# A change to a kernel

A Trainium2 kernel in raw Bass. Each change is traced through the code before it is run; then its result is given, and at the end why.

## The inputs

From the reference program:

~~~python
kernel_name = 'mk_xattn_ffn_d4_seqx_r8_f45ad8'
~~~

The reference program's inputs, by name, type and shape:

~~~text
x: float32 [4, 256, 128]
ctx_1024: float32 [4, 256, 128]
_lenS2: int32 [4]
mask_BxS2_bf1: bool [4, 256]
mask_1x1xSxS2_if1: int32 [1, 1, 256, 256]
L0_xattn_W_q: float32 [128, 128]
L0_xattn_W_k: float32 [128, 128]
L0_xattn_W_v: float32 [128, 128]
L0_xattn_W_o: float32 [128, 128]
L0_ffn_shared_w1: float32 [512, 128]
L0_ffn_shared_b1: float32 [512]
L0_ffn_shared_w2: float32 [128, 512]
L0_ffn_shared_b2: float32 [128]
L0_ffn_router_w: float32 [8, 128]
L0_ffn_router_b: float32 [8]
L0_ffn_spec_w1: float32 [8, 512, 128]
L0_ffn_spec_b1: float32 [8, 512]
L0_ffn_spec_w2: float32 [8, 128, 512]
L0_ffn_spec_b2: float32 [8, 128]
L1_xattn_wq: float32 [128, 128, 8]
L1_xattn_wk: float32 [128, 128, 8]
L1_xattn_wv: float32 [128, 128, 8]
L1_xattn_bu: float32 [128, 8]
L1_xattn_bv: float32 [128, 8]
L1_xattn_wo: float32 [128, 8, 128]
L1_xattn_pos_w: float32 [128, 128]
L1_ffn_g1: float32 [128]
L1_ffn_be1: float32 [128]
L1_ffn_mix_w: float32 [128, 128]
L1_ffn_mix_b: float32 [128]
L1_ffn_g2: float32 [128]
L1_ffn_be2: float32 [128]
L1_ffn_router_w: float32 [128, 8]
L1_ffn_w1: float32 [8, 128, 512]
L1_ffn_b1: float32 [8, 512]
L1_ffn_w2: float32 [8, 512, 128]
L1_ffn_b2: float32 [8, 128]
L2_xattn_w_q: float32 [128, 128]
L2_xattn_w_k: float32 [128, 128]
L2_xattn_w_v: float32 [128, 128]
L2_xattn_w_o: float32 [128, 128]
L2_ffn_Wr: float32 [128, 8]
L2_ffn_W1: float32 [8, 128, 512]
L2_ffn_W2: float32 [8, 512, 128]
L3_xattn_Wq: float32 [128, 128]
L3_xattn_bq: float32 [128]
L3_xattn_Wk: float32 [128, 128]
L3_xattn_bk: float32 [128]
L3_xattn_Wv: float32 [128, 128]
L3_xattn_bv: float32 [128]
L3_xattn_Wo: float32 [128, 128]
L3_xattn_bo: float32 [128]
L3_ffn_wr: float32 [128, 8]
L3_ffn_br: float32 [8]
L3_ffn_w1: float32 [8, 128, 512]
L3_ffn_b1: float32 [8, 512]
L3_ffn_w2: float32 [8, 512, 128]
L3_ffn_b2: float32 [8, 128]
~~~

## The kernel

This version passes the check below. Parts that the changes do not touch are left out, as marked.

~~~python
import concourse.bass as bass
from concourse import mybir
from contextlib import ExitStack
B, S, D = 4, 256, 128
TOK = B * S
NT = TOK // 128
F, E = 512, 8
FC = F // 128
H1 = 8
BH1 = B * H1
POS = 128
WIN = 2 * S - 1
LN_EPS = 1e-5
BIG_NEG = -float(2 ** 30)
L0_NEG = -float(2 ** 32)
L1_NEG = -3.0e38
NARROW = {"a0": (8, 16, 0.25), "a2": (16, 8, float(8 ** -0.5)), "a3": (16, 8, 1.0)}
LAYER_OF = {"a0": 0, "a2": 1, "a3": 2}
PAIRS = ((0, 0), (0, 1), (1, 0), (1, 1), (0, 2), (2, 0))
MASK_ROW = 96
ROWS = {"a0": 128, "a2": 96, "a3": 96}
FFN = {"f0": (9, 2), "f1": (8, 2), "f2": (8, 2), "f3": (8, 1)}
def build(nc, A, out):
# ... lines 24 to 26 left out
    ctx = ExitStack()
    with ctx:
        def sb(name, shape, dt=fp32):
            return ctx.enter_context(nc.sbuf_tensor(name, shape, dt))
        made = {}
        def sem(name):
            if name not in made:
                made[name] = ctx.enter_context(nc.semaphore(name.replace(".", "_")))
            return made[name]
        narrow = {k: B * h for k, (h, _, _) in NARROW.items()}
        COUNTS = {n: [("a0", c("a0")), ("a2", c("a2")), ("a3", c("a3"))] for n, c in {
            **dict.fromkeys(("k", "kt", "v", "va", "q", "qt", "qp"), lambda k: 2), "kp": lambda k: 1,
            **dict.fromkeys(("S", "nm", "e", "T", "pv"), lambda k: narrow[k]),
            "pte": lambda k: narrow[k] - narrow[k] // 4, "pta": lambda k: narrow[k] // 4,
            **dict.fromkeys(("oe", "ot", "att"), lambda k: narrow[k] // 4),
            **dict.fromkeys(("attT", "ate", "out"), lambda k: B)}.items()}
# ... lines 43 to 48 left out
        norms = halves(("a0", "f0", "a1")) + inner(("f1", "f1b", "f1c")) + halves(("a2", "f2", "a3", "f3"))
        COUNTS |= {"mv": [(k, 1) for k in norms], "rstd": [(k, 1) for k in norms], "xn": [(k, 4) for k in norms]}
        turns = halves(("ctx", "a0", "f0", "a1")) + inner(("f1", "f1n")) + halves(("a2", "f2", "a3", "f3"))
        COUNTS |= {n: [(k, 1) for k in turns] for n in ("tr", "nT")}
        COUNTS["x"] = [("a0", B), ("a1", NT), ("a2", B), ("a3", B)]
        def at(key, name, v):
            base = 0
            for k, total in COUNTS[name]:
                if k == key:
                    assert 0 < v <= total, (key, name, v)
                    return sem(name), base + v
                base += total
# ... lines 61 to 69 left out
        x = sb("x_res", [128, NT, D])
        xn = place("xn", 0, [128, NT, D])
        xm = sb("xm", [128, NT, D])
        nT = [place("nT0", 4096, [128, TOK]), sb("nT1", [128, TOK])]
        cx = sb("cx", [128, NT, D])
        cT = sb("cT", [128, TOK])
        W = sb("W", [128, 9, 2 * F])
        aw = sb("aw", [128, 12, D])
        big = sb("big", [128, 18432])
        late = sb("late", [128, 8192])
        P = [place(f"P{i}", 8192 + 2048 * i, [128, 2, S]) for i in range(2)]
        PTs = [place(f"PTs{i}", 12288 + 2048 * i, [128, 2, S]) for i in range(2)]
# ... lines 82 to 89 left out
        QT = sb("QT", [128, TOK])
        KT = sb("KT", [128, TOK])
        Os = [sb("Os0", [128, S]), sb("Os1", [128, S])]
        att = [sb("att0", [128, 2, D]), sb("att1", [128, 2, D])]
        attT = [sb("attT0", [128, S]), sb("attT1", [128, S])]
        rc = sb("rc", [128, 2, 4])
        madd2 = sb("madd2", [128, 2, S], bf16)
        leni = sb("leni", [128, B], i32)
        lenf = sb("lenf", [128, B])
        qpos = sb("qpos", [128, NT])
        qmask = sb("qmask", [128, NT])
        m1u = sb("m1u", [128, 2 * B], u8)
        m1f = sb("m1f", [128, 2 * B])
        m1bh = sb("m1bh", [128, 2, BH1])
        qkb = sb("qkb", [128, 2])
        rows = sb("rows", [128, 7, D])
# ... lines 106 to 108 left out
        b2 = sb("b2", [9, 3, D])
        mixw = sb("mixw", [128, D])
# ... lines 111 to 116 left out
        bub = sb("bub", [128, 2, H1])
        bst = sb("bst", [128, 2, H1])
        r1 = sb("r1", [128, 4])
        r2 = sb("r2", [128, 4])
        keyrow = big[:, 17920:18176]
        combT = KT[0:9, :]
        m2i = xm[:, 0:4, :].rearrange("p t d -> p (t d)").bitcast(i32).rearrange("p (t k) -> p t k", t=2)
        cmp_a, cmp_b = (QT[:, 512 * i:512 * (i + 1)].rearrange("p (t e f) -> p t e f", t=NT, e=E) for i in range(2))
        Qs, Ks = (big[:, 8192 * i:8192 * (i + 1)].bitcast(bf16).rearrange("p (h t) -> p h t", h=16) for i in range(2))
        parts = big[:, 16384:17920].bitcast(bf16).rearrange("p (c t) -> p c t", c=3)
        T1 = big[:, 0:4096].rearrange("p (q n) -> p q n", n=BH1)
        Q1 = [big[:, 4096 + 2048 * i:6144 + 2048 * i].bitcast(bf16).rearrange("p (q n) -> p q n", n=BH1)
              for i in range(3)]
        ST = big[:, 10240:18432].rearrange("p (c n q) -> p c n q", c=2, n=BH1)
        Va = late[:, 0:4096].rearrange("p (t h w) -> p t h w", t=NT, w=32)
        hid = [late[:, 4096 + 2048 * i:6144 + 2048 * i].rearrange("p (c t) -> p c t", c=FC) for i in range(2)]
        PTs.append(late[:, 4096:4608].rearrange("p (c q) -> p c q", c=2))
        wide = late[:, :].rearrange("p (w h m) -> p w h m", w=8, h=H1)
        WQT, WKT, WVT, WO = (wide[:, i] for i in range(4))
        AQK, CVO = WQT, WVT
        WQ = xm
        QF = late[:, 7168:8192].rearrange("p (s t) -> p s t", s=2)
        PWf = QT
        PW = [KT[:, 256 * i:256 * (i + 1)].bitcast(bf16) for i in range(3)]
        QR = [Os[i][:, :] for i in range(2)]
        GT = [att[i][:, 0, :] for i in range(2)]
        nL, nH = (place(n, 4096 * i, [128, TOK], fp32r) for i, n in enumerate(("nL", "nH")))
        wH, wL = ([place(f"{n}{i}", o + 2048 * i, [128, F], fp32r) for i in range(2)] for n, o in (("wH", 8192), ("wL", 12288)))
        scratch = nc.dram_tensor("parts_scratch", [2, 128, 3, TOK], bf16, kind="Internal").ap()
        bank = [ctx.enter_context(nc.psum_tensor(f"bank{i}", [128, 512], fp32)) for i in range(8)]
        M = [6, 7]
        PVB = [4, 5, M[1]]
        def bank_of(name, usual):
            return 7 if name in ("f1.0", "f1n.0") else M[usual]
# ... lines 151 to 157 stand in the diff
        KV_STEP = {"f1": 8, "f2": 5}
        def bias_step(key, hf):
            return 5 if (key, hf) == ("f1", 0) else 3
        AFTER = dict(zip(ORDER, ORDER[1:]))
        SLOTLOAD = {"f0": 1, "f1": 2, "f2": 3, "f3": 4}
        def x_ready(eng, key, hf=1):
            n = len(ORDER) if key == "out" else ORDER.index(key)
            if n == 0:
                eng.wait_ge(sem("ld.x"), 16)
            elif ORDER[n - 1] in FFN:
                eng.wait_ge(*at(ORDER[n - 1], "acc", (hf + 1) * FFN[ORDER[n - 1]][0]))
            elif ORDER[n - 1] == "a1":
# ... lines 170 to 181 stand in the diff
                    sp.wait_ge(*at(prev, "down", FFN[prev][0] + e + 1))
                sp.dma_start(W[:, e, 0:F], A[f"{key}.w1"][e]).then_inc(sem(f"w.slot{e}"), 16)
                sp.dma_start(W[:, e, F:2 * F].rearrange("p (c d) -> p c d", c=FC),
# ... lines 185 to 191 stand in the diff
                     (rw[:, :, :], A["rw"].rearrange("l d e -> d l e")),
                     (b1[:, 0, :], A["f0.b1"]),
                     (b1[:, 1, 0:8 * FC], A["f1.b1"]),
                     (b1[:, 2, 0:8 * FC], A["f3.b1"]),
                     (b2[:, 0, :], A["f0.b2"]), (b2[0:8, 1, :], A["f1.b2"]), (b2[0:8, 2, :], A["f3.b2"]),
                     (mixw[:, :], A["mixw"]),
# ... lines 198 to 204 stand in the diff
                cols = slice(0, TOK) if half is None else slice(512 * half, 512 * (half + 1))
                dst = (Qs, Ks)[side]
                if side:
                    sp.wait_ge(*at(key, "kp", 1))
# ... lines 209 to 215 stand in the diff
                sp.dma_start(scratch[side, :, :, cols], parts[:, :, cols]).then_inc(sem("st.w"), 16)
                sp.wait_ge(sem("st.w"), done)
                src = scratch[side].rearrange("(h i) c t -> i h c t", i=d)
                for r, pair in enumerate(PAIRS):
# ... lines 220 to 225 stand in the diff
                expert("f0", e)
            sp.wait_ge(*at("a0", "pv", narrow["a0"]))
            sp.wait_ge(sem("c.masks"), 1)
            for i, n in enumerate(("wqT", "wkT", "wvT", "wo")):
                sp.dma_start(wide[:, i], A[f"a1.{n}"]).then_inc(sem("ld.wide"), 16)
            sp.dma_start(WQ[:, :, :], A["a1.wq"]).then_inc(sem("ld.wide"), 16)
            sp.wait_ge(*at("f0", "comb", 2))
            sp.dma_start(PWf[:, 0:WIN], A["a1.pos"]).then_inc(sem("ld.pos"), 16)
            for e in range(8):
                expert("f1", e)
            for key, nxt in (("a2", "f2"), ("a3", "f3")):
                stack(key, 1)
                for e in range(8):
                    if e == 4:
                        stack(key, 0, 0)
                    expert(nxt, e)
                stack(key, 0, 1)
            x_ready(sp, "out")
            sp.dma_start(out.rearrange("(t p) d -> p t d", p=128), x[:, :, :]).then_inc(sem("stored"), 16)
            sp.wait_ge(sem("stored"), 16)
        @block.gpsimd
        def _(pool):
            chain = [0]
            def link(ins):
                chain[0] += 1
                ins.then_inc(sem("pool.chain"), 1)
                pool.wait_ge(sem("pool.chain"), chain[0])
            link(pool.memset(ident[:, :], 0.0))
            link(pool.affine_select(out=ident[:, :], in_=ident[:, :], compare_op=ALU.not_equal, fill=1.0, base=0,
                                    pattern=[[-1, 128]], channel_multiplier=1))
# ... lines 256 to 265 stand in the diff
            pool.affine_select(out=lowert[:, :, :], in_=lowert[:, :, :], compare_op=ALU.is_gt, fill=0.0, base=0,
                               pattern=[[1, E], [-1, E]], channel_multiplier=0).then_inc(sem("c.rest"), 1)
            pool.wait_ge(sem("c.rest"), 1)
            link(pool.memset(comb[:, :, :], 1.0))
            pool.memset(Va[:, :, :, :], 0.0).then_inc(sem("c.Va"), 1)
            def layer_norm_rstd(name):
                ts = slice(4 * int(name[-1]), 4 * int(name[-1]) + 4)
                pool.wait_ge(*at(name, "mv", 1))
                link(pool.tensor_scalar(rstd[:, ts], mv[:, ts, 1], LN_EPS, None, ALU.add))
                pool.tensor_tensor(rstd[:, ts], rstd[:, ts], half[:, ts], ALU.pow).then_inc(sem("rstd"), 1)
                pool.wait_ge(*at(name, "rstd", 1))
            for name in norms:
                layer_norm_rstd(name)
                if name == "f1c.1":
# ... lines 280 to 286 stand in the diff
            v = nc.vector
            def link(ins):
                chain[0] += 1
                ins.then_inc(sem("dve.chain"), 1)
                dve.wait_ge(sem("dve.chain"), chain[0])
            def norm_stats(key, hf, src):
                n = norms.index(f"{key}.{hf}")
                if n:
                    dve.wait_ge(*at(norms[n - 1], "xn", 4))
                for t in range(4 * hf, 4 * hf + 4):
                    ins = v.bn_stats(stats[:, t, :], src[:, t, :])
                link(ins)
                for t in range(4 * hf, 4 * hf + 4):
                    ins = v.bn_aggr(mv[:, t, :], stats[:, t, :])
                ins.then_inc(sem("mv"), 1)
            def norm_apply(key, hf, src, dst):
                dve.wait_ge(*at(f"{key}.{hf}", "rstd", 1))
                for t in range(4 * hf, 4 * hf + 4):
                    v.tensor_scalar(dst[:, t, :], src[:, t, :], mv[:, t, 0:1], rstd[:, t:t + 1],
                                    ALU.subtract, ALU.mult).then_inc(sem("xn"), 1)
            def query_parts(key, hf):
                dve.wait_ge(sem("st.w"), 16 * (3 * LAYER_OF[key] + 1))
                dve.wait_ge(*at(key, "qt", hf + 1))
# ... lines 310 to 334 stand in the diff
                link(v.tensor_tensor(f, f, p0, ALU.subtract))
                link(v.tensor_copy(p1, f))
                v.tensor_tensor(p2, f, p1, ALU.subtract).then_inc(sem(done), 1)
            def keys_parts(key):
                n = LAYER_OF[key]
                dve.wait_ge(*at(key, "kt", 2))
                if n:
                    dve.wait_ge(sem("st.w"), 16 * 3 * n)
# ... lines 343 to 349 stand in the diff
                    dve.wait_ge(*at(key, "v", c + 1))
                    src = bank[M[c]][:, :].rearrange("p (t h w) -> p t h w", t=4, w=d)
                    dst = Vk[:, 4 * c:4 * c + 4, :, 0:d]
                    for t in range(4):
                        if key == "a3":
                            ins = v.tensor_tensor(dst[:, t], src[:, t], rows[:, 5, :].rearrange("p (h w) -> p h w", w=d), ALU.add)
                        else:
                            ins = v.tensor_copy(dst[:, t], src[:, t])
                    ins.then_inc(sem("va"), 1)
            def attention(key):
                H, d, _ = NARROW[key]
# ... lines 361 to 372 stand in the diff
                def evacuate(i):
                    dve.wait_ge(*at(key, "T", i + 1))
                    if i >= 3:
                        dve.wait_ge(*at(key, "pv", i - 2))
                    v.tensor_copy(PTs[i % 3][:, :, :], bank[2 + i % 2][:, :].rearrange("p (c q) -> p c q", c=2))\
                        .then_inc(sem("pte"), 1)
                def normalise(g):
                    b, j = g // G, g % G
                    src = bank[PVB[g % 3]][:, 256:512].rearrange("p (t h w) -> p t h w", t=2, w=32)
                    dve.wait_ge(*at(key, "ot", g + 1))
                    if g:
                        dve.wait_ge(*at(key, "att", g))
                    link(v.reciprocal(rc[:, :, :], src[:, :, :, d]))
                    if key == "a0":
                        link(v.tensor_tensor(rc[:, :, :], rc[:, :, :],
                                             qmask[:, 2 * b:2 * b + 2].unsqueeze(2).broadcast_to([128, 2, 4]), ALU.mult))
                    for t in range(2):
                        if t == 0 and b >= 2 and j == 0:
                            dve.wait_ge(*at(key, "attT", b - 1))
                        ins = v.tensor_tensor(att[b % 2][:, t, 4 * d * j:4 * d * (j + 1)].rearrange("p (h w) -> p h w", w=d),
                                              src[:, t, :, 0:d], rc[:, t, :].unsqueeze(2).broadcast_to([128, 4, d]), ALU.mult)
                    ins.then_inc(sem("att"), 1)
                def residual(b):
                    dve.wait_ge(*at(key, "out", b + 1))
                    xs = x[:, 2 * b:2 * b + 2, :]
                    ins = v.tensor_tensor(xs, xs, bank[M[0]][:, 0:256].rearrange("p (t d) -> p t d", t=2), ALU.add)
                    if key == "a3":
# ... lines 400 to 402 left out
                for i in range(n + 17):
                    if i < n:
                        dve.wait_ge(*at(key, "S", i + 1))
# ... lines 406 to 411 left out
                    if i >= H + 12 and (i - H - 12) % H == 0 and (i - H - 12) // H < B:
# ... lines 413 to 425 left out
            def split_input(key, hf):
# ... lines 427 to 429 left out
                v.tensor_tensor(nL[:, cols], nT[1][:, cols], nH[:, cols].bitcast(fp32), ALU.subtract).then_inc(sem("np"), 1)
            def split_weights(key, u):
# ... lines 432 to 441 left out
                v.tensor_tensor(wL[u % 2][:, :], W[:, e, 0:F], wH[u % 2][:, :].bitcast(fp32), ALU.subtract).then_inc(sem("wp"), 1)
            def router(key, hf):
# ... lines 444 to 451 left out
                if key in ("f0", "f3"):
                    r = int(key == "f3")
                    v.tensor_tensor(lgh, src, rb[:, r:r + 1, :].broadcast_to([128, 4, E]), ALU.add).then_inc(sem("lgc"), 1)
# ... lines 455 to 457 left out
                if keep == 2:
                    link(v.tensor_reduce(tmaxh, lgh, AX.X, ALU.max))
                    v.tensor_tensor(exh, lgh, tmaxh.unsqueeze(2).broadcast_to([128, 4, E]), ALU.subtract).then_inc(sem("d"), 1)
                other = lgh.unsqueeze(2).broadcast_to([128, 4, E, E])
                own = lgh.unsqueeze(3).broadcast_to([128, 4, E, E])
                v.tensor_tensor(ca, other, own, ALU.is_gt)
                link(v.tensor_tensor(cb, other, own, ALU.is_equal))
                link(v.tensor_tensor(cb, cb, lowert[:, :, :].unsqueeze(1).broadcast_to([128, 4, E, E]), ALU.mult))
                link(v.tensor_tensor(ca, ca, cb, ALU.add))
                link(v.tensor_reduce(selh, ca, AX.X, ALU.add))
                if keep == 1:
                    v.tensor_scalar(combh, selh, float(keep), None, ALU.is_lt).then_inc(sem("comb"), 1)
                    return
                link(v.tensor_scalar(selh, selh, float(keep), None, ALU.is_lt))
# ... lines 472 to 474 left out
                link(v.tensor_tensor(selh, selh, exh, ALU.mult))
# ... lines 476 to 478 left out
                v.tensor_tensor(combh, selh, tsumh.unsqueeze(2).broadcast_to([128, 4, E]), ALU.mult).then_inc(sem("comb"), 1)
            def position_windows():
                dve.wait_ge(sem("ld.pos"), 16)
# ... lines 482 to 484 left out
                link(v.tensor_tensor(res, pw, PW[0][:, 0:WIN], ALU.subtract))
                link(v.tensor_copy(PW[1][:, 0:WIN], res))
                v.tensor_tensor(PW[2][:, 0:WIN], res, PW[1][:, 0:WIN], ALU.subtract).then_inc(sem("a1.pw"), 1)
            def ffn(key):
# ... lines 489 to 500 left out
                for u in range(2 * nE):
# ... lines 502 to 516 left out
                    for i in range(4):
                        t = 4 * hf + i
                        ins = v.scalar_tensor_tensor(x[:, t, :], bank[4 + u % 2][:, 128 * i:128 * (i + 1)], comb[:, t, e:e + 1],
                                                     x[:, t, :], ALU.mult, ALU.add)
# ... lines 521 to 529 left out
                    if u == KV_STEP.get(key, 99) + 1:
                        keys_parts(NEXT[key])
                    if u == KV_STEP.get(key, 99) + 2:
                        values(NEXT[key])
# ... lines 534 to 540 left out
            def wide_attention():
# ... lines 542 to 544 left out
                for qh in range(2):
                    for h in range(H1):
                        k = qh * H1 + h
                        dve.wait_ge(sem("a1.qf"), k + 1)
                        parts = [q.rearrange("p q (b h) -> p b q h", h=H1)[:, :, :, h] for q in Q1]
                        qs = QF[:, k % 2, :].rearrange("p (b q) -> p b q", b=B)
                        rs = P[k % 2][:, :, :].rearrange("p c (b q) -> p (c b) q", q=128)
                        link(v.tensor_tensor(rs, qs, parts[0], ALU.subtract))
                        link(v.tensor_copy(parts[1], rs))
                        v.tensor_tensor(parts[2], rs, parts[1], ALU.subtract).then_inc(sem("a1.q"), 1)
                    for u in range(16):
                        n = qh * 16 + u
                        qb, c = divmod(u, 2)
                        dve.wait_ge(sem("a1.S"), n + 1)
                        if u == 0 and qh:
                            dve.wait_ge(sem("a1.T0"), 32)
                        v.tensor_tensor(ST[:, c, :, 16 * qb:16 * qb + 16].rearrange("p n q -> p q n"),
                                        bank[n % 4][:, :].rearrange("p (q n) -> p q n", n=BH1),
                                        m1bh[:, c:c + 1, :].broadcast_to([128, 16, BH1]), ALU.add).then_inc(sem("a1.st"), 1)
                    def head_max(i):
                        dve.wait_ge(sem("a1.T0"), i + 1)
                        v.tensor_reduce(r1[:, i % 4:i % 4 + 1], bank[i % 2][:, 0:256], AX.X, ALU.max, negate=True)\
                            .then_inc(sem("a1.nm"), 1)
                    def head_scale(i):
# ... lines 569 to 571 left out
                        v.tensor_scalar(p, p, r2[:, i % 4:i % 4 + 1], None, ALU.mult).then_inc(sem("a1.p"), 1)
# ... lines 573 to 578 left out
                    for i in range(32 + 5):
# ... lines 580 to 585 left out
                        if i >= 11 + 1 and (i - 12) % 8 == 0 and (i - 12) // 8 < B:
# ... lines 587 to 592 left out
            def inner_layer(hf, stage):
# ... lines 594 to 601 left out
                elif stage == 2:
                    norm_apply("f1b", hf, xn, xm)
                    dve.wait_ge(*at(f"f1b.{hf}", "xn", 4))
                    link(v.tensor_tensor(xm[:, ts, :], xm[:, ts, :], row(0, 4), ALU.mult))
# ... lines 606 to 616 left out
                elif stage == 4:
                    norm_apply("f1c", hf, xm, xn)
                    dve.wait_ge(*at(f"f1c.{hf}", "xn", 4))
                    link(v.tensor_tensor(xn[:, ts, :], xn[:, ts, :], row(3, 4), ALU.mult))
                    v.tensor_tensor(xn[:, ts, :], xn[:, ts, :], row(4, 4), ALU.add).then_inc(sem("f1.n2"), 1)
            for key in ORDER:
                if key in NARROW:
                    attention(key)
                elif key == "a1":
                    wide_attention()
                else:
                    ffn(key)
        @block.scalar
        def _(act):
            a = nc.scalar
            def copy_T(key, hf, dst):
                act.wait_ge(*at(f"{key}.{hf}", "tr", 1))
                a.activation(dst[:, 512 * hf:512 * (hf + 1)], bank[bank_of(f"{key}.{hf}", hf if key == "ctx" else 0)][:, :], ACT.Copy).then_inc(sem("nT"), 1)
            def queries(key, hf):
                scale = NARROW[key][2]
                act.wait_ge(*at(key, "q", hf + 1))
                qt = QT[:, 512 * hf:512 * (hf + 1)]
                if key == "a3":
                    ins = a.activation(qt, bank[M[1 - hf]][:, :], ACT.Identity, bias=qkb[:, 0:1])
                else:
                    ins = a.activation(qt, bank[M[1 - hf]][:, :], ACT.Copy, scale=scale)
                ins.then_inc(sem("qt"), 1)
            def router(key, hf):
                if FFN[key][1] == 2:
                    act.wait_ge(*at(key, "d", hf + 1))
                    exh = ex[:, 4 * hf:4 * hf + 4, :]
# ... lines 648 to 654 stand in the diff
                    kt = KT[:, 512 * c:512 * (c + 1)]
                    if key == "a3":
                        ins = a.activation(kt, bank[M[c]][:, :], ACT.Identity, bias=qkb[:, 1:2])
                    else:
                        ins = a.activation(kt, bank[M[c]][:, :], ACT.Copy)
                    ins.then_inc(sem("kt"), 1)
            def attention(key):
                H, d, scale = NARROW[key]
                n = B * H
                if key == "a0":
                    project(key)
                    copy_T(key, 0, nT[0])
                    queries(key, 0)
                ffn_key = AFTER[key]
                for i in range(n + 17):
                    if i < n:
                        act.wait_ge(*at(key, "nm", i + 1))
                        if i >= 2:
                            act.wait_ge(*at(key, "T", i - 1))
                        for t in range(2):
                            ins = a.activation(P[i % 2][:, t, :], bank[i % 2][:, 256 * t:256 * (t + 1)], ACT.Exp,
                                               bias=negmax[:, i % 4, t:t + 1])
                        ins.then_inc(sem("e"), 1)
                    if 2 <= i <= n + 1 and on_act(i - 2):
                        act.wait_ge(*at(key, "T", i - 1))
                        if i >= 5:
# ... lines 681 to 685 left out
                        act.wait_ge(*at(key, "pv", 4 * g + 4))
                        if g >= 2:
                            act.wait_ge(*at(key, "ot", g - 1))
                        a.activation(Os[g % 2][:, :], bank[PVB[g % 3]][:, 0:256], ACT.Copy).then_inc(sem("oe"), 1)
                    if i >= H + 10 and (i - H - 10) % H == 0 and (i - H - 10) // H < B:
                        b = (i - H - 10) // H
                        act.wait_ge(*at(key, "attT", b + 1))
                        if b >= 2:
                            act.wait_ge(*at(key, "out", b - 1))
                        a.activation(attT[b % 2][:, :], bank[6][:, 0:256], ACT.Copy).then_inc(sem("ate"), 1)
                    if i == 5:
                        copy_T(key, 1, nT[0])
                    if i == 7:
                        queries(key, 1)
                    if i == 2 * H + 17:
                        copy_T(ffn_key, 0, nT[1])
                    if i == 2 * H + 18:
                        router(ffn_key, 0)
            def wide_weights(i):
                act.wait_ge(sem("a1.pre"), i + 1)
                if i < 4:
                    dst = (AQK, CVO)[i // 2][:, 4 * (i % 2):4 * (i % 2) + 4, :]
                    ins = a.activation(dst, bank[M[i % 2]][:, :].rearrange("p (h m) -> p h m", h=4), ACT.Copy)
                else:
                    ins = a.activation(bst[:, 0, :], bank[M[0]][:, 0:H1], ACT.Copy, scale=float(D) ** -0.5)
                ins.then_inc(sem("a1.w"), 1)
# ... lines 712 to 717 stand in the diff
                    hf, e = divmod(u, nE)
                    for c in range(FC):
                        act.wait_ge(*at(key, "up", FC * u + c + 1))
                        if c == 0 and u >= 2:
                            act.wait_ge(*at(key, "down", u - 1))
                        dst = hid[u % 2][:, c, :]
                        if bi is None:
                            ins = a.activation(dst, bank[c][:, :], func)
                        else:
                            ins = a.activation(dst, bank[c][:, :], func, bias=b1[:, bi, FC * e + c:FC * e + c + 1])
                        ins.then_inc(sem("h"), 1)
                    if key == "f1":
                        if u == 0:
                            router(key, 0)
                        if u == 3:
                            copy_T("f1", 1, nT[0])
                        if u == 6:
                            copy_T("f1n", 1, nT[1])
                    elif u == 2:
                        copy_T(key, 1, nT[1])
                    if u == (7 if key == "f1" else 3):
                        router(key, 1)
                    if e == bias_step(key, hf) + 1 and key != "f2":
                        act.wait_ge(*at(key, "cT", hf + 1))
                        a.activation(combT[0:nE, 512 * hf:512 * (hf + 1)], bank[M[1]][0:nE, :], ACT.Copy)\
                            .then_inc(sem("cTe"), 1)
                    if key == "f0" and 6 <= u < 11:
# ... lines 745 to 751 left out
            def wide_attention():
                scale = float(D) ** -0.5
                act.wait_ge(sem("a1.w"), 5)
                copy_T("a1", 1, nT[0])
                for qh in range(2):
                    for m in range(2 * H1):
                        h = m % H1
                        act.wait_ge(sem("a1.t"), 2 * H1 * qh + m + 1)
                        src = bank[4 + m % 4][:, :].rearrange("p (b q) -> p b q", b=B)
                        if m < H1:
                            k = qh * H1 + h
                            if k >= 2:
                                act.wait_ge(sem("a1.q"), k - 1)
                            if m == 0 and qh:
                                act.wait_ge(sem("a1.S"), 16)
                            a.activation(QF[:, k % 2, :], bank[4 + m % 4][:, :], ACT.Identity,
                                         bias=bst[:, 1, h:h + 1], scale=scale)
                            a.activation(Q1[0].rearrange("p q (b h) -> p b q h", h=H1)[:, :, :, h], src, ACT.Identity,
                                         bias=bst[:, 1, h:h + 1], scale=scale).then_inc(sem("a1.qf"), 1)
                        else:
                            a.activation(T1.rearrange("p q (b h) -> p b q h", h=H1)[:, :, :, h], src, ACT.Identity,
                                         bias=bst[:, 0, h:h + 1], scale=scale).then_inc(sem("a1.te"), 1)
                    i0 = qh * 32
                    for j in range(33):
                        i = i0 + j
                        if j < 32:
# ... lines 778 to 782 left out
                            a.activation(P[i % 2][:, 0, :], bank[i % 2][:, 0:256], ACT.Exp, bias=r1[:, i % 4:i % 4 + 1],
# ... lines 784 to 802 left out
        def _(pe):
# ... lines 804 to 809 left out
            def turn(key, hf, src, ready):
                k = bank_of(f"{key}.{hf}", hf if key == "ctx" else 0)
# ... lines 812 to 820 left out
            def queries(key, hf):
                pe.wait_ge(*at(f"{key}.{hf}", "nT", 1))
                dst = take(M[1 - hf])
                mm(dst[:, :], aw[:, 4 * LAYER_OF[key], :], nT[0][:, 512 * hf:512 * (hf + 1)], start=True, stop=True).then_inc(sem("q"), 1)
                reader[M[1 - hf]] = at(key, "qt", hf + 1)
            def logits(key, hf):
                nTk = nT[1]
                pe.wait_ge(sem("ld.small"), SMALL)
# ... lines 829 to 837 left out
            turn("ctx", 0, cx, lambda t: (sem("ld.ctx"), 16))
            turn("ctx", 1, cx, lambda t: (sem("ld.ctx"), 16))
            pe.wait_ge(sem("ld.aw"), 16)
            pe.wait_ge(*at("ctx.1", "nT", 1))
            def keys(key):
                w = 4 * LAYER_OF[key]
                for c in range(2):
                    dst = take(M[c])
                    mm(dst[:, :], aw[:, w + 1, :], cT[:, 512 * c:512 * (c + 1)], start=True, stop=True).then_inc(sem("k"), 1)
                    reader[M[c]] = at(key, "kt", c + 1)
            def values(key):
                w = 4 * LAYER_OF[key]
                for c in range(2):
                    dst = take(M[c])
                    for i in range(4):
                        t = 4 * c + i
                        ins = mm(dst[:, 128 * i:128 * (i + 1)], cT[:, 128 * t:128 * (t + 1)], aw[:, w + 2, :], start=True, stop=True)
                    ins.then_inc(sem("v"), 1)
                    reader[M[c]] = at(key, "va", c + 1)
            def attention(key):
                H, d, _ = NARROW[key]
                G = H // 4
                n = B * H
                w = 4 * LAYER_OF[key]
                R = ROWS[key]
                if key == "a0":
                    keys(key)
                    values(key)
                    turn_norm(key, 0)
# ... lines 867 to 873 stand in the diff
                        pe.wait_ge(sem(f"st.q{b // 2}"), 16 * len(PAIRS) * (LAYER_OF[key] + 1))
                    dst = take(i % 2)
                    for t in range(2):
                        o = dst[:, 256 * t:256 * (t + 1)]
                        ins = mm(o, Qs[0:R, h, S * b + 128 * t:S * b + 128 * (t + 1)], Ks[0:R, h, S * b:S * (b + 1)],
                                 start=True, stop=key != "a2")
                        if key == "a2":
                            ins = mm(o, identb[:, :], madd2[:, t, :], start=False, stop=True)
                    ins.then_inc(sem("S"), 1)
                    reader[i % 2] = at(key, "e", i + 1)
                def transpose_p(i):
                    pe.wait_ge(*at(key, "e", i + 1))
                    dst = take(2 + i % 2)
                    for c in range(2):
                        for t in range(2):
                            ins = tr(dst[:, 256 * c + 128 * t:256 * c + 128 * (t + 1)], P[i % 2][:, t, 128 * c:128 * (c + 1)], ident[:, :])
                    ins.then_inc(sem("T"), 1)
                    reader[2 + i % 2] = probs_in_sbuf(key, i)
                def probs_v(i):
                    b, h = divmod(i, H)
                    g, j = divmod(i, 4)
                    pe.wait_ge(*probs_in_sbuf(key, i))
                    if i == 0:
                        pe.wait_ge(*at(key, "va", 2))
                    dst = take(PVB[g % 3]) if j == 0 else bank[PVB[g % 3]]
                    for c in range(2):
                        ins = mm(dst[32 * j:32 * (j + 1), 0:256], Va[:, 2 * b + c, h, :], PTs[i % 3][:, c, :],
# ... lines 901 to 915 left out
                def out_project(b):
                    pe.wait_ge(*at(key, "ate", b + 1))
                    dst = take(M[0])
                    for t in range(2):
                        ins = mm(dst[:, 128 * t:128 * (t + 1)], attT[b % 2][:, 128 * t:128 * (t + 1)], aw[:, w + 3, :], start=True, stop=True)
                    ins.then_inc(sem("out"), 1)
                    reader[M[0]] = at(key, "x", b + 1)
                for i in range(n + 17):
# ... lines 924 to 931 left out
                    if i >= H + 9 and (i - H - 9) % H == 0 and (i - H - 9) // H < B:
                        out_transpose((i - H - 9) // H)
                    if i >= H + 11 and (i - H - 11) % H == 0 and (i - H - 11) // H < B:
# ... lines 935 to 943 left out
            def wide_weights(i):
                pe.wait_ge(sem("ld.wide"), 16 * 5)
# ... lines 946 to 951 left out
                else:
                    for h in range(H1):
                        ins = mm(dst[:, h:h + 1], WKT[:, h, :], bub[:, 0, h:h + 1], start=True, stop=True)
                ins.then_inc(sem("a1.pre"), 1)
                reader[M[i % 2]] = (sem("a1.w"), i + 1)
            def ffn(key, nTk):
# ... lines 958 to 999 left out
                for u in range(2 * nE):
# ... lines 1001 to 1018 left out
                    if u == KV_STEP.get(key, 99) + 1:
                        values(NEXT[key])
# ... lines 1021 to 1038 left out
            def wide_attention():
                turn_norm("a1", 1)
                pe.wait_ge(*at("a1.1", "nT", 1))
                xq = nT[0][:, :].rearrange("p (b s q) -> p b s q", b=B, s=2)
                for qh in range(2):
                    for m in range(2 * H1):
                        h = m % H1
                        k = qh * H1 + h
                        kb = 4 + m % 4
                        dst = take(kb)
                        mm(dst[:, :].rearrange("p (b q) -> p b q", b=B), (WQ, AQK)[m // H1][:, h, :], xq[:, :, qh, :],
                           start=True, stop=True).then_inc(sem("a1.t"), 1)
                        reader[kb] = (sem("a1.te" if m >= H1 else "a1.qf"), k + 1)
                    pe.wait_ge(sem("a1.te"), 8 * (qh + 1))
                    def content(u):
# ... lines 1054 to 1056 left out
                        for b in range(B):
                            mm(dst[:, :, H1 * b:H1 * (b + 1)], cT[:, S * b + 128 * c:S * b + 128 * (c + 1)],
                               T1[:, 16 * qb:16 * qb + 16, H1 * b:H1 * (b + 1)], start=b == 0, stop=False, skip_group_check=True)
# ... lines 1060 to 1063 left out
                    for u in range(16):
# ... lines 1065 to 1069 left out
                        for qi in range(16):
                            off = S - 1 - (128 * qh + 16 * qb + qi) + 128 * c
# ... lines 1072 to 1074 left out
                        ins.then_inc(sem("a1.S"), 1)
                        reader[n % 4] = (sem("a1.st"), n + 1)
                    pe.wait_ge(sem("a1.st"), 16 * (qh + 1))
                    def scores_q(i, j):
                        b, h = divmod(j, H1)
# ... lines 1080 to 1091 left out
                    def probs_ctx(i, j):
                        b = j // H1
# ... lines 1094 to 1099 left out
                    def out_head(i, j):
                        b, h = divmod(j, H1)
                        pe.wait_ge(sem("a1.g"), i + 1)
                        dst = take(out_bank(qh, b)) if h == 0 else bank[out_bank(qh, b)]
                        mm(dst[:, 0:128], GT[i % 2], CVO[:, h, :], start=h == 0, stop=h == H1 - 1).then_inc(sem("a1.o"), 1)
                        if h == H1 - 1:
                            reader[out_bank(qh, b)] = at("a1", "x", B * qh + b + 1)
# ... lines 1107 to 1127 left out
def kernel(**inputs):
# ... lines 1129 to 1133 left out
    row = np.arange(WIN) - (S - 1) + POS // 2
    row = np.clip(np.where(row < 0, row + POS, row), 0, POS - 1)
    cols = lambda a: np.ascontiguousarray(a.reshape(-1, 128).T)
    aw = []
    for n in ("L0_xattn_W_", "L2_xattn_w_", "L3_xattn_W"):
        aw += [T(g[n + s]) for s in "qkvo"]
    a = {
        "x": g["x"].reshape(TOK, D), "ctx": g["ctx_1024"].reshape(TOK, D), "lens": g["_lenS2"],
        "mask1": np.ascontiguousarray(g["mask_BxS2_bf1"].reshape(2 * B, 128).T).view(np.uint8),
        "mask2": g["mask_1x1xSxS2_if1"].reshape(S, S),
        "aw": np.stack(aw),
        "qkb": T(np.stack([g["L3_xattn_bq"], g["L3_xattn_bk"]])),
        "rows": np.stack([g["L1_ffn_g1"], g["L1_ffn_be1"], g["L1_ffn_mix_b"], g["L1_ffn_g2"], g["L1_ffn_be2"],
# ... lines 1147 to 1168 left out
    o = nc.dram_tensor("out_x", (TOK, D), mybir.dt.float32, kind="ExternalOutput").ap()
    build(nc, handles, o)
    r = run_bass_kernel_spmd(nc, [arrays], core_ids=[0])
    return r.results[0]["out_x"].reshape(B, S, D)
~~~

## The check

Each version is built for the chip and then run in the instruction-level simulator with its race detector on. The run must end, and the outputs must be finite and agree with the reference within bounds. A version can fail by a data race, a semaphore race, a deadlock, NaN or inf, wrong values, a read of memory that it has not written, or a refusal by the build. The simulator fills memory that was never written with NaN and refuses most reads of bytes that still belong to an earlier tile.

## Change 1, to the kernel above

~~~diff
--- before.py
+++ after.py
@@ -151,7 +151,7 @@
         def out_bank(qh, b):
             return 6 if qh else 6 + b % 2
         block = ctx.enter_context(nc.Block())
-        SMALL = 16 * 16
+        SMALL = 16 * 15
         nexp = lambda key: FFN[key][0]
         ORDER = ["a0", "f0", "a1", "f1", "a2", "f2", "a3", "f3"]
         NEXT = {"f1": "a2", "f2": "a3"}
@@ -170,12 +170,12 @@
                 eng.wait_ge(*at("a1", "x", B + 2 * (hf + 1)))
             else:
                 eng.wait_ge(*at(ORDER[n - 1], "x", 2 * (hf + 1)))
-        loads = {"ld.ctx": 16, "ld.x": 16, "ld.aw": 16, "ld.small": 16 * 18}
         @block.sync
         def _(sp):
             sp.dma_start(cx[:, :, :], A["ctx"].rearrange("(t p) d -> p t d", p=128)).then_inc(sem("ld.ctx"), 16)
+            sp.dma_start(aw[:, 0:4, :], A["aw"][0:4].rearrange("w i o -> i w o")).then_inc(sem("ld.aw"), 16)
             sp.dma_start(x[:, :, :], A["x"].rearrange("(t p) d -> p t d", p=128)).then_inc(sem("ld.x"), 16)
-            sp.dma_start(aw[:, :, :], A["aw"].rearrange("w i o -> i w o")).then_inc(sem("ld.aw"), 16)
+            sp.dma_start(leni[:, :], bass.AP(A["lens"].tensor, 0, [[0, 128], [1, B]])).then_inc(sem("ld.lens"), 16)
             def expert(key, e):
                 prev = {"f1": "f0", "f2": "f1", "f3": "f2"}.get(key)
                 if prev and e < FFN[prev][0]:
@@ -185,7 +185,6 @@
                              A[f"{key}.w2"][e].rearrange("(c p) d -> p c d", p=128)).then_inc(sem(f"w.slot{e}"), 16)
             small = [(m2i[:, :, :], A["mask2"].rearrange("(t p) k -> p t k", p=128)),
                      (m1u[:, :], A["mask1"]),
-                     (leni[:, :], bass.AP(A["lens"].tensor, 0, [[0, 128], [1, B]])),
                      (qkb[:, :], A["qkb"]),
                      (rows[:, :, :], bass.AP(A["rows"].tensor, 0, [[0, 128], [D, 7], [1, D]])),
                      (rb[:, :, :], bass.AP(A["rb"].tensor, 0, [[0, 128], [E, 2], [1, E]])),
@@ -198,7 +197,7 @@
                      (bub[:, 0, :], A["bu"]), (bub[:, 1, :], A["bv"])]
             for dst, src in small:
                 sp.dma_start(dst, src).then_inc(sem("ld.small"), 16)
-            loads["ld.small"] = 16 * len(small)
+            sp.dma_start(aw[:, 4:12, :], A["aw"][4:12].rearrange("w i o -> i w o")).then_inc(sem("ld.aw2"), 16)
             def stack(key, side, half=None):
                 H, d, _ = NARROW[key]
                 n = LAYER_OF[key]
@@ -209,7 +208,7 @@
                     if key == "a3":
                         sp.wait_ge(*at("a2", "S", narrow["a2"]))
                     elif key == "a2":
-                        sp.wait_ge(sem("c.zero"), 2)
+                        sp.wait_ge(sem("c.zero"), 1)
                 else:
                     sp.wait_ge(*at(key, "qp", half + 1))
                 done = 16 * (3 * n + (1 if side else 2 + half))
@@ -220,6 +219,9 @@
                     sp.dma_start(dst[r * d:(r + 1) * d, 0:H, cols], src[:, :, pair[side], cols])\
                       .then_inc(sem("st.k" if side else f"st.q{half}"), 16)
             stack("a0", 1)
+            sp.wait_ge(sem("c.maskrow"), 1)
+            sp.dma_start(Ks[MASK_ROW:MASK_ROW + 1, 1:8, :], Ks[MASK_ROW:MASK_ROW + 1, 0:1, :].broadcast_to([1, 7, TOK]))\
+              .then_inc(sem("ld.mask"), 16)
             stack("a0", 0, 0)
             stack("a0", 0, 1)
             for e in range(9):
@@ -256,10 +258,9 @@
             pool.tensor_copy(identb[:, :], ident[:, :]).then_inc(sem("c.ident"), 1)
             pool.wait_ge(sem("c.ident"), 1)
             link(pool.memset(half[:, :], -0.5))
-            link(pool.memset(Qs[96:128, 0:8, :], 0.0))
-            pool.memset(Ks[96:128, 0:8, :], 0.0).then_inc(sem("c.zero"), 1)
-            pool.wait_ge(sem("c.zero"), 1)
-            link(pool.iota(keyrow[:, :], pattern=[[1, S]], base=0, channel_multiplier=0, allow_small_or_imprecise_dtypes=True))
+            pool.iota(keyrow[:, :], pattern=[[1, S]], base=0, channel_multiplier=0, allow_small_or_imprecise_dtypes=True)\
+                .then_inc(sem("c.keyrow"), 1)
+            pool.wait_ge(sem("c.keyrow"), 1)
             link(pool.iota(qpos[:, :].rearrange("p (b t) -> p b t", t=2), pattern=[[0, B], [128, 2]], base=0,
                            channel_multiplier=1, allow_small_or_imprecise_dtypes=True))
             link(pool.memset(lowert[:, :, :], 1.0))
@@ -280,7 +281,7 @@
                     pool.wait_ge(sem("a1.o"), 2 * BH1)
                     link(pool.memset(Va[:, :, :, :], 0.0))
                     pool.memset(big[:, 0:16384], 0.0).then_inc(sem("c.zero"), 1)
-                    pool.wait_ge(sem("c.zero"), 2)
+                    pool.wait_ge(sem("c.zero"), 1)
         @block.vector
         def _(dve):
             chain = [0]
@@ -310,25 +311,30 @@
                 split(QT, slice(512 * hf, 512 * (hf + 1)), "qp")
             def row(i, n=NT):
                 return rows[:, i:i + 1, :].broadcast_to([128, n, D])
-            dve.wait_ge(sem("ld.small"), SMALL)
-            dve.wait_ge(sem("c.rest"), 1)
-            v.tensor_scalar(madd2[:, :, :], m2i[:, :, :], 0.0, BIG_NEG, ALU.is_equal, ALU.mult)
-            link(v.tensor_copy(lenf[:, :], leni[:, :]))
-            dve.wait_ge(sem("c.zero"), 1)
-            v.memset(Qs[MASK_ROW:MASK_ROW + 1, 0:8, :], 1.0)
-            for b in range(B):
+            def mask_row():
+                dve.wait_ge(sem("ld.lens"), 16)
+                dve.wait_ge(sem("c.keyrow"), 1)
+                link(v.tensor_copy(lenf[:, :], leni[:, :]))
                 r = MASK_ROW
-                v.tensor_scalar(Ks[r:r + 1, 0:8, S * b:S * (b + 1)], keyrow[r:r + 1, :].unsqueeze(1).broadcast_to([1, 8, S]),
-                                lenf[r:r + 1, b:b + 1], L0_NEG, ALU.is_ge, ALU.mult)
-                v.tensor_scalar(qmask[:, 2 * b:2 * b + 2], qpos[:, 2 * b:2 * b + 2], lenf[:, b:b + 1], None, ALU.is_lt)
-            link(v.tensor_copy(m1f[:, :], m1u[:, :]))
-            link(v.tensor_scalar(m1f[:, :], m1f[:, :], 1.0, -L1_NEG, ALU.subtract, ALU.mult))
-            for c in range(2):
-                ins = v.tensor_copy(m1bh[:, c, :].rearrange("p (b h) -> p b h", h=H1),
-                                    m1f[:, :].rearrange("p (b c) -> p b c", c=2)[:, :, c:c + 1].broadcast_to([128, B, H1]))
-            link(v.tensor_scalar(bst[:, 1, :], bub[:, 1, :], float(D) ** -0.5, None, ALU.mult))
-            ins = v.memset(r1[:, :], 0.0)
-            ins.then_inc(sem("c.masks"), 1)
+                for b in range(B):
+                    ins = v.tensor_scalar(Ks[r:r + 1, 0, S * b:S * (b + 1)], keyrow[r:r + 1, :], lenf[r:r + 1, b:b + 1], L0_NEG,
+                                          ALU.is_ge, ALU.mult)
+                ins.then_inc(sem("c.maskrow"), 1)
+            def masks():
+                dve.wait_ge(sem("ld.small"), SMALL)
+                dve.wait_ge(sem("c.rest"), 1)
+                v.tensor_scalar(madd2[:, :, :], m2i[:, :, :], 0.0, BIG_NEG, ALU.is_equal, ALU.mult)
+                for b in range(B):
+                    v.tensor_scalar(qmask[:, 2 * b:2 * b + 2], qpos[:, 2 * b:2 * b + 2], lenf[:, b:b + 1], None, ALU.is_lt)
+                link(v.tensor_copy(m1f[:, :], m1u[:, :]))
+                link(v.tensor_scalar(m1f[:, :], m1f[:, :], 1.0, -L1_NEG, ALU.subtract, ALU.mult))
+                for c in range(2):
+                    v.tensor_copy(m1bh[:, c, :].rearrange("p (b h) -> p b h", h=H1),
+                                  m1f[:, :].rearrange("p (b c) -> p b c", c=2)[:, :, c:c + 1].broadcast_to([128, B, H1]))
+                link(v.tensor_scalar(bst[:, 1, :], bub[:, 1, :], float(D) ** -0.5, None, ALU.mult))
+                v.memset(r1[:, :], 0.0).then_inc(sem("c.masks"), 1)
+            v.memset(Qs[96:128, 0:8, :], 1.0).then_inc(sem("c.rows"), 1)
+            link(v.memset(Ks[96:128, 0:8, :], 0.0))
             def split(src, cols, done):
                 f, (p0, p1, p2) = src[:, cols], (parts[:, c, cols] for c in range(3))
                 link(v.tensor_copy(p0, f))
@@ -343,7 +349,7 @@
                 split(KT, slice(0, TOK), "kp")
             def values(key):
                 H, d, _ = NARROW[key]
-                dve.wait_ge(*((sem("c.Va"), 1) if key == "a0" else (sem("c.zero"), 2)))
+                dve.wait_ge(*((sem("c.Va"), 1) if key == "a0" else (sem("c.zero"), 1)))
                 Vk = Va[:, :, 0:H, :]
                 v.memset(Vk[:, :, :, d:d + 1], 1.0)
                 for c in range(2):
@@ -361,12 +367,14 @@
                 G = H // 4
                 n = B * H
                 if key == "a0":
-                    keys_parts(key)
-                    values(key)
                     x_ready(dve, key, 0)
                     norm_stats(key, 0, x)
+                    keys_parts(key)
                     norm_apply(key, 0, x, xn)
+                    mask_row()
+                    values(key)
                     query_parts(key, 0)
+                    masks()
                 x_ready(dve, key, 1)
                 norm_stats(key, 1, x)
                 ffn_key = AFTER[key]
@@ -648,7 +656,6 @@
                     a.activation(exh, exh, ACT.Exp).then_inc(sem("ex"), 1)
             copy_T("ctx", 0, cT)
             copy_T("ctx", 1, cT)
-            act.wait_ge(sem("ld.small"), SMALL)
             def project(key):
                 for c in range(2):
                     act.wait_ge(*at(key, "k", c + 1))
@@ -712,6 +719,7 @@
             def ffn(key, nTk):
                 nE, keep = FFN[key]
                 bi = {"f0": 0, "f1": 1, "f3": 2}.get(key)
+                act.wait_ge(sem("ld.small"), SMALL)
                 func = {"f0": ACT.Gelu_apprx_tanh, "f1": ACT.Silu, "f2": ACT.Relu, "f3": ACT.Gelu}[key]
                 nxt = AFTER.get(key)
                 for u in range(2 * nE):
@@ -867,7 +875,12 @@
                     queries(key, 0)
                 ffn_key = AFTER[key]
                 pe.wait_ge(sem("st.k"), 16 * len(PAIRS) * (LAYER_OF[key] + 1))
-                pe.wait_ge(sem("c.masks"), 1)
+                if key == "a0":
+                    pe.wait_ge(sem("c.rows"), 1)
+                    pe.wait_ge(sem("ld.mask"), 16)
+                    pe.wait_ge(sem("ld.aw2"), 16)
+                else:
+                    pe.wait_ge(sem("c.masks"), 1)
                 def scores(i):
                     b, h = divmod(i, H)
                     if h == 0 and b % 2 == 0:
~~~

### Trace

1. The diff, hunk by hunk.
- `SMALL` goes from 16\*16 to 16\*15. The `loads` dict goes.
- SP: `aw` is loaded in two parts, `aw[:, 0:4]` on `ld.aw` and `aw[:, 4:12]` on the new `ld.aw2`. `leni` moves out of `small` onto the new `ld.lens`.
- `stack("a2", 1)` waits `c.zero` 1 instead of 2.
- SP: after `stack("a0", 1)` comes a wait on `c.maskrow`, then a DMA copying `Ks[96, 0]` to `Ks[96, 1:8]` on `ld.mask`.
- Pool: both early memsets (Qs, Ks rows 96:128) go. `keyrow` iota increments `c.keyrow`. The late wait on `c.zero` becomes 1.
- DVE: the mask preamble splits into `mask_row()` and `masks()`. Two memsets on rows 96:128 move to DVE (Qs to 1.0, Ks to 0.0).
- DVE `values` waits `c.zero` 1 for a2/a3. The a0 order becomes stats, keys_parts, apply, mask_row, values, query_parts, masks.
- ACT: the `ld.small` wait moves into `ffn`.
- PE: a0 waits `c.rows`, `ld.mask`, `ld.aw2`; the others wait `c.masks`.

2. Count of `small`. Entries: m2i, m1u, leni, qkb, rows, rb, rw, three b1, three b2, mixw, two bub = 16. Without leni there are 15, so `ld.small` ends at 240 = `SMALL`. Waiting for the full total means all have landed, since nothing else increments it.

3. `c.zero`. The old increments were the Ks memset (1) and the `big` memset after `f1c.1` (2). Only the second is left. Waiters: pool itself, SP `stack("a2", 1)`, DVE `values` for a2 and a3, all at 1. The removed DVE `wait_ge(sem("c.zero"), 1)` covered pool's memset, which is gone. No waiter for 2 remains in the printed lines, and none can pass early.

4. Content of rows 96:128 in a0. ROWS is 128; the PAIRS take 6\*16 = 96 rows. Qs rows 96..127 are all 1.0 now, where formerly only row 96 was. Does this add junk to the scores? Ks rows 97..127 are 0.0 for heads 0..7, so each product is 1\*0. Row 96 gives 1 times the mask. Each score gets 0 or -2^32, exact in bf16. Same result. For a2/a3, R = 96 leaves those rows unread.

5. Order of writes to Ks row 96. DVE runs `link(v.memset(Ks[96:128, 0:8, :], 0.0))`, which waits for completion. `mask_row` then waits `ld.lens` 16 and `c.keyrow` 1, links the lenf copy, and writes four column blocks b=0: 0:256 through b=3: 768:1024 of head 0. The last one increments `c.maskrow`. The earlier three are on the same strict-FIFO engine with disjoint outputs, so its completion covers them. SP waits and copies into heads 1:8, whose zeroes are already complete. PE waits `ld.mask` 16, which reaches head 0 and rows 97:128 transitively, and `c.rows` for Qs.

6. Is the mask DMA legal? Source `[1, 7, 1024]` with step 0 in dim 1, destination seven rows of 2 KiB in partition 96. Per the Trainium skill's DMA page a source may repeat while a destination may not name an element twice; the destination names each once. Both sides are bf16, so HWDGE needs no cast. Partition comes from dim 0. The source head 0 does not overlap destination heads 1:8.

7. Do the concurrent stack DMAs touch row 96? They write `dst[r*d:(r+1)*d, 0:H, cols]`, r=5 ending at row 96 exclusive. Formerly the mask writes came before `kp`; now DVE may write row 96 while those are in flight. The partitions are disjoint.

8. keyrow sits at `big` 17920:18176, parts at 16384:17920, Ks at 8192:16384. No aliasing with the split that now precedes its read. ST overwrites it later from DVE itself, after `c.keyrow`.

9. Deadlock trace of the start. Pool reaches `layer_norm_rstd("a0.0")` without any DVE input. DVE: `ld.x`, stats, `mv` 1; `kt` 2 comes from ACT, which needs k from PE, which needs ctx turns and `ld.aw`. Nothing there needs DVE. `kp` releases SP's store. `norm_apply` waits `rstd` 1 from pool. `mask_row` raises `c.maskrow`. `values` needs `v` 1 and 2; PE's `take` waits only for `kt`. After `va`, PE turns xn, ACT copies, queries give `qt` 1. `query_parts` waits `st.w` 16, posted by SP's first store before SP stops at `c.maskrow`. `qp` 1 then releases `stack("a0", 0, 0)`. No cycle; `masks` needs just SP loads and `c.rest`.

10. Reuse of parts: `query_parts` overwrites it after `st.w` 16, the completed key store. xn at 0..4096 bytes is written earlier than before; nT0 starts at 4096 and P0 at 8192, so no earlier reader is hit. `norm_stats("a0", 1)` still waits `xn` 4.

11. Late `masks()`. It reads m2i, an alias of xm. The first overwriter is `WQ`, and SP waits `c.masks` 1 before it. qmask is read in `normalise`, later on DVE, with linked instructions in between. qpos is covered by `c.rest`. madd2 is read by PE only in a2, which waits `c.masks`. The link on `bst` follows the `m1bh` copies; `bst[:, 1]` reaches ACT through `c.masks`, `ld.wide`, `a1.pre`.

12. Dropped waits on ACT and PE. ACT in a0 reads no small tensor: `project` and `queries` take qkb only for a3. b1 is read in `ffn` after its wait. PE reads rw after `logits` waits `SMALL`. aw[:, 0:4] serves a0 including `w + 3`; indices 4..11 are used for a2/a3, after `ld.aw2`.

13. Operands: `keyrow[96:97, :]` and the output are both [1, 256]; the scalar is on the same partition. The Qs and Ks memsets start at partition 96 in SBUF. `loads` may have an unseen use in a left-out line; no printed one remains, and the PE turns name semaphores directly.

14. Weighing: no fault was found. The riskiest new access is PE's read of Ks row 96 filled partly by DVE and partly by DMA; `pe.wait_ge(sem("ld.mask"), 16)` after `sp.wait_ge(sem("c.maskrow"), 1)` closes it. The forecast is a pass.

Verdict before the run: it passes the check (chance of passing: 88 in 100).

### Result

The version passed the check.

## Why change 1 passed

A near version failed with a semaphore race:

~~~text
SemaphoreRace: SP (I-83) increments semaphore 101:ld_aw from 16 to 32 and is not ordered after PE (I-5724)'s wait for it >= 16, which can be met by SP (I-65) (incremented it to 16) and also by this update: on hardware the wait may pass after either.
~~~

From that version to this one:

~~~diff
--- before.py
+++ after.py
@@ -198,5 +198,5 @@
             for dst, src in small:
                 sp.dma_start(dst, src).then_inc(sem("ld.small"), 16)
-            sp.dma_start(aw[:, 4:12, :], A["aw"][4:12].rearrange("w i o -> i w o")).then_inc(sem("ld.aw"), 16)
+            sp.dma_start(aw[:, 4:12, :], A["aw"][4:12].rearrange("w i o -> i w o")).then_inc(sem("ld.aw2"), 16)
             def stack(key, side, half=None):
                 H, d, _ = NARROW[key]
@@ -879,5 +879,5 @@
                     pe.wait_ge(sem("c.rows"), 1)
                     pe.wait_ge(sem("ld.mask"), 16)
-                    pe.wait_ge(sem("ld.aw"), 32)
+                    pe.wait_ge(sem("ld.aw2"), 16)
                 else:
                     pe.wait_ge(sem("c.masks"), 1)
~~~

The place most easily broken is the split load of `aw`. SP issues `aw[:, 0:4, :]`, then x, the lens and 15 small DMAs, then `aw[:, 4:12, :]`, with no wait between the halves. PE's early `pe.wait_ge(sem("ld.aw"), 16)` stands before a0's reads of slots 0 to 3, the first of which is slot 1 in `keys("a0")`. It means "first half landed" only while no other increment of `ld.aw` can come before both that wait and the first half's own increments. The line that keeps this is `.then_inc(sem("ld.aw2"), 16)` on the second half, paired with `pe.wait_ge(sem("ld.aw2"), 16)`.

The near version put both halves on `ld.aw` and waited for 32 later. Its message says SP (I-83) takes `ld_aw` from 16 to 32, unordered after PE (I-5724)'s wait for 16, which I-65 meets. I-65 is likely the first half, I-83 the second, and I-5724 the early wait.

The rule, from the message: an increment that could also meet a wait must be ordered after it, or after the increments that the wait counts. The Trainium skill's DMA page gives the hardware reason: up to 16 engines each add 1 independently, so two DMAs in flight on one semaphore can reach 16 before the first has fully landed. PE could then read unlanded weights; not run on a chip. Waiting for 32 protects only the later reader.

The trace in hindsight. The forecast was right. Steps 9 and 5 carry it: the start has no cycle, and row 96 goes from memset to DVE blocks to DMA to PE in order. Step 2's count holds: 16 entries less `leni` is 15, so 240. Step 12 placed the right wait before slots 4 to 11. It never asked why the second half needs its own semaphore, or whether PE's wait for 16 on `ld.aw` has a single source; that is the near version's fault. Step 14 chose the mask row as the riskiest access and left this one out. The pass settles step 13's doubt about a use of `loads` in left-out lines, since the build accepted the kernel. Step 10 rested on the left-out `place` helper.

To carry over. When one DMA is split in two and an early reader waits for the first part alone, check that the second part increments another semaphore, or is issued only after that wait is known to have passed or the first part's increments are known to have arrived. A larger later wait does not protect the early one.
